# A change to a kernel

A Trainium2 kernel in raw Bass. Each change is traced through the code before it is run; then its result is given, and at the end why.

## The inputs

From the reference program:

~~~python
kernel_name = 'mk_gnn_preln_d2_gnn_r8_896af3'
_drawn_inputs = setup_inputs
def setup_inputs(seed: int=0):
    np.random.seed(seed)
    _w = jnp.asarray
    def _rec_inputs():
        import jax
        import jax.numpy as jnp
        _gk = jax.random.key(seed)
        x = -8.776e-05 + 1 * jax.random.normal(jax.random.fold_in(_gk, 1), (1250, 512), jnp.float32)
        _s = jax.random.randint(jax.random.fold_in(_gk, 2), (20000,), 0, 1250, jnp.int32)
        _d = jax.random.randint(jax.random.fold_in(_gk, 3), (20000,), 0, 1250, jnp.int32)
        _loop = jnp.arange(1250, dtype=jnp.int32)
        src = jnp.concatenate([_s, _d, _loop])
        dst = jnp.concatenate([_d, _s, _loop])
        _o = jnp.argsort(dst, stable=True)
        src = src[_o]
        dst = dst[_o]
        edge_weight = jax.random.uniform(jax.random.fold_in(_gk, 13), (41250,), jnp.float32, 0.0, 0.999998)
        return (x, src, dst, edge_weight)
    x, src, dst, edge_weight = _rec_inputs()
    def _L0_gnn_setup():
        import jax, jax.numpy as jnp
        import numpy as np
        N_NODES = 1250
        N_EDGES = 20000
        D_FEAT = 512
        OUT_CH = 512
        key = jax.random.key(seed)
        k1, k2, k3, k4 = jax.random.split(key, 4)
        x = jax.random.normal(k1, (N_NODES, D_FEAT), dtype=jnp.float32)
        edge_index = jax.random.randint(k2, (N_EDGES, 2), 0, N_NODES, dtype=jnp.int64)
        W = jax.random.normal(k3, (OUT_CH, 2 * D_FEAT), dtype=jnp.float32) / np.sqrt(2 * D_FEAT)
        b = jax.random.normal(k4, (OUT_CH,), dtype=jnp.float32) * 0.01
        return {'x': x, 'edge_index': edge_index, 'num_local_nodes': N_NODES, 'W': W, 'b': b}
    _L0_gnn_all = _L0_gnn_setup()
    _L0_gnn_in = {k: v for k, v in _L0_gnn_all.items() if k in ('W', 'b')}
    del _L0_gnn_all
    def _L1_gnn_setup():
        import jax, jax.numpy as jnp
        import numpy as np
        N_NODES = 12500
        N_EDGES = 50000
        IN_FT = 512
        OUT_FT = 512
        key = jax.random.key(seed)
        k_feat, k_ei, k_ew, k_w, k_a = jax.random.split(key, 5)
        feat = jax.random.normal(k_feat, (N_NODES, IN_FT), dtype=jnp.float32)
        edge_index = jax.random.randint(k_ei, (2, N_EDGES), 0, N_NODES, dtype=jnp.int64)
        edge_weight = jax.random.uniform(k_ew, (N_EDGES,), dtype=jnp.float32)
        bound = float(np.sqrt(6.0 / (IN_FT + OUT_FT)))
        W = jax.random.uniform(k_w, (OUT_FT, IN_FT), dtype=jnp.float32, minval=-bound, maxval=bound)
        alpha = jnp.array(0.25, dtype=jnp.float32)
        return {'feat': feat, 'edge_index': edge_index, 'edge_weight': edge_weight, 'num_nodes': N_NODES, 'W': W, 'alpha': alpha}
    _L1_gnn_all = _L1_gnn_setup()
    _L1_gnn_in = {k: v for k, v in _L1_gnn_all.items() if k in ('W', 'alpha')}
    del _L1_gnn_all
    return {'x': x, 'src': src, 'dst': dst, 'edge_weight': edge_weight, 'L0_gnn_W': _L0_gnn_in['W'], 'L0_gnn_b': _L0_gnn_in['b'], 'L1_gnn_W': _L1_gnn_in['W'], 'L1_gnn_alpha': _L1_gnn_in['alpha']}
def setup_inputs(seed=0):
    import zlib
    import numpy as np
    out = dict(_drawn_inputs(seed))
    spreads = {}
    factors = {'L0_gnn_b': 3.811}
    for name, (base, spread) in spreads.items():
        noise = np.random.default_rng([zlib.crc32(name.encode()), seed]).standard_normal(out[name].shape)
        drawn = base * np.exp(spread * noise) if base else spread * noise
        out[name] = jnp.asarray(drawn.astype(out[name].dtype))
    for name, factor in factors.items():
        out[name] = (out[name] * factor).astype(out[name].dtype)
    return out
~~~

## The kernel

This version passes the check below. Parts that the changes do not touch are left out, as marked.

~~~python
from contextlib import ExitStack
import concourse.bass as bass
from concourse import mybir
ALU = mybir.AluOpType
ACT = mybir.ActivationFunctionType
AX = mybir.AxisListType
F32 = mybir.dt.float32
F32R = mybir.dt.float32r
BF16 = mybir.dt.bfloat16
F16 = mybir.dt.float16
I32 = mybir.dt.int32
U16 = mybir.dt.uint16
P = 128
N = 1250
D = 512
E = 41250
BN = 125
NBLK = N // BN
NBKT = NBLK * NBLK
EROWS = 125
ECOLS = E // EROWS
TILE = 128
GRP = 4
SPREADS = 2
PAIR = 2
# ... lines 26 to 31 left out
NT = MIXC + PURE
AGRP = MGRP + NGRP
# ... lines 34 to 36 left out
TABLE_FIELDS = 2
# ... lines 38 to 42 left out
CHUNK = 66
NCHUNK = ECOLS // CHUNK
PICK = 7
NPICK = -(-NBKT // PICK)
HCOLS = 11
KINDS = ["AADADADADAVDADAADADADAADADADVADAD" * 2] * (NCHUNK - 1) + ["DAADVADADAV" * 6]
PE_COLS = [(k, c) for k in range(NCHUNK) for c in range(CHUNK) if KINDS[k][c] != "D"]
DMA_COLS = [(k, c) for k in range(NCHUNK) for c in range(CHUNK) if KINDS[k][c] == "D"]
FIRST = [sum(at < k for at, _ in PE_COLS) for k in range(NCHUNK + 1)]
ACT_BEFORE = [sum(KINDS[k][c] == "A" for k, c in PE_COLS[:q]) for q in range(len(PE_COLS))]
DVE_BEFORE = [sum(KINDS[k][c] == "V" for k, c in PE_COLS[:q]) for q in range(len(PE_COLS))]
BATCH = 14
BATCHES_OF = [range(k * BATCH, len(DMA_COLS), 2 * BATCH) for k in range(2)]
SENT = [sum(min(BATCH, len(DMA_COLS) - n) for n in BATCHES_OF[k]) for k in range(2)]
# ... lines 57 to 64 stand in the diff
HI_AT, LOW_AT, LO_AT = (19, 23), (23, 26), (27, 29)
UNROLL = 4
TURNS = (NGRP - 4) // UNROLL
REST = 2 + TURNS * UNROLL
KC = D // P
# ... lines 70 to 76 left out
def build(nc, x, src, dst, edge_weight, w0, b0, w1, alpha, out):
    rows_dram = nc.dram_tensor("edge_rows", [2, AGRP, GRP * P], BF16).ap()
    table_dram = nc.dram_tensor("edge_table", [1 + P * NT, TABLE_FIELDS], F32).ap()
    with ExitStack() as top:
        def sb(name, shape, dt, scope=top, side="left"):
            return scope.enter_context(nc.sbuf_tensor(name, shape, dt, side=side))
        def sem(name):
            return top.enter_context(nc.semaphore(name))
# ... lines 85 to 106 left out
        with ExitStack() as early:
            w_in = sb("w_in", [P, KC, 2 * D], F32, early, "right")
            zeros = sb("zeros", [P, NT, TABLE_FIELDS], F32, early, "right")
            def early_sb(name, shape, dt):
                return sb(name, shape, dt, early, "right")
            ones = early_sb("ones", [P, P], F32)
            before = early_sb("before", [P, P], F32)
# ... lines 114 to 118 left out
            zt = early_sb("zt", [EROWS, NBKT], F32)
            tiles_of = early_sb("tiles_of", [EROWS, NBKT], F32)
            tiles_to = early_sb("tiles_to", [EROWS, NBKT], F32)
            tile_base = early_sb("tile_base", [EROWS, NBKT], F32)
            slot_base = early_sb("slot_base", [EROWS, NBKT], F32)
            both = early_sb("both", [EROWS, NMIX], F32)
            own_mix = early_sb("own_mix", [NBKT, NBP * NBLK, 2], F32)
# ... lines 126 to 131 stand in the diff
            by_group = early_sb("by_group", [EROWS, ECOLS // HCOLS, NBLK, HCOLS], BF16)
        scope_ab = ExitStack()
        a_hi = sb("a_hi", [BN, NBLK * D], F32R, scope_ab, "right")
        a_lo = sb("a_lo", [BN, NBLK * D], F32R, scope_ab, "right")
        b_hi = sb("b_hi", [BN, NBLK * D], F32R, scope_ab, "right")
        b_lo = sb("b_lo", [BN, NBLK * D], F32R, scope_ab, "right")
        with ExitStack() as scope:
            def sb1(name, shape, dt, where=scope):
                return sb(name, shape, dt, where)
# ... lines 141 to 153 left out
            with ExitStack() as ranks:
                hot = sb1("hot", [EROWS + 3, NBKT, CHUNK], BF16, ranks)
            with ExitStack() as back:
# ... lines 157 to 159 left out
                started = sb1("started", [NBKT, PURE], F32, back)
                odd = sb1("odd", [P, MIXC], F32, back)
                spare_d = sb1("spare_d", [P, NT], F32, back)
            hot_room = sb1("hot_room", [P, NBKT * CHUNK], BF16)
# ... lines 164 to 178 stand in the diff
            lane = sb1("lane", [EROWS, 2, CHUNK], F32)
            row_no = sb1("row_no", [EROWS, ECOLS], I32)
            mix_no = sb1("mix_no", [EROWS, ECOLS], F32)
# ... lines 182 to 188 stand in the diff
            psum = scope.enter_context(nc.psum_tensor("psum1", [P, 8, 512], F32))
            code_ps = psum[:, 0, 0:NT]
            weight_ps = psum[:, 1, 0:NT]
            hist_ps = psum[0:HCOLS * NBLK, 0, 0:HCOLS * NBLK]
# ... lines 193 to 200 stand in the diff
            dst_in = sem("dst_in")
            weight_in = sem("weight_in")
            x_in = [sem(f"x_in{part}") for part in range(2)]
# ... lines 204 to 221 left out
            base_col = sem("base_col")
            base_out = sem("base_out")
            table_coef = sem("table_coef")
            started_ready = sem("started_ready")
            tables_ps = sem("tables_ps")
            counted = sem("counted")
# ... lines 228 to 234 stand in the diff
            slot_bases = sem("slot_bases")
            rows_in = sem("rows_in")
            hot_made = sem("hot_made")
            prefixed = sem("prefixed")
            planes_clear = sem("planes_clear")
            picked = sem("picked")
# ... lines 241 to 256 left out
            ones_row_r = sem("ones_row_r")
# ... lines 258 to 266 left out
            with nc.Block() as block:
                @block.sync
                def _(sp):
                    for rows in SPLIT:
                        sp.dma_start(src_i[rows], src.rearrange("(p c) -> p c", p=EROWS)[rows]).then_inc(src_in, 16)
                    def load_x(part):
                        for rows in SPLIT:
                            sp.dma_start(S[rows, X_PARTS[part]],
                                         x.rearrange("(b p) d -> p b d", p=BN)[rows, X_PARTS[part]]).then_inc(x_in[part], 16)
                    load_x(0)
                    sp.dma_start(bias_row[:], b0.rearrange("(a d) -> a d", a=1)).then_inc(small_in, 16)
# ... lines 278 to 297 stand in the diff
                    sp.dma_start(raw.rearrange("p t f -> p (t f)"),
                                 table_dram[1:1 + P * NT].rearrange("(p t) f -> p (t f)", p=P)).then_inc(table_in, 16)
                    sp.wait_ge(table_in, 16)
                    sp.wait_ge(small_in, 32)
                @block.gpsimd
                def _(pool):
                    steps = [0]
                    def own(ins):
                        steps[0] += 1
                        ins.then_inc(pool_own, 1)
                        pool.wait_ge(pool_own, steps[0])
# ... lines 309 to 311 left out
                    pool.affine_select(out=ident[:], in_=ones[:], compare_op=ALU.is_equal, fill=0.0, base=0,
                                       pattern=[[-1, P]], channel_multiplier=1).then_inc(consts, 1)
                    own(pool.affine_select(out=before[:], in_=ones[:], compare_op=ALU.is_gt, fill=0.0, base=0,
                                           pattern=[[1, P]], channel_multiplier=-1))
                    pool.affine_select(out=before[:], in_=before[:], compare_op=ALU.is_gt, fill=1.0, base=EROWS,
                                       pattern=[[0, P]], channel_multiplier=-1).then_inc(consts, 1)
                    pool.memset(zeros[:], 0.0).then_inc(cleared, 1)
# ... lines 319 to 331 stand in the diff
                    own(pool.tensor_scalar(t3, t2, -MAGIC, -float(NBLK), ALU.add, ALU.mult))
                    own(pool.tensor_tensor(t1, n_bkt, t3, ALU.add))
                    own(pool.tensor_scalar(t2, t1, -1.0, 1.0, ALU.mult, ALU.add))
                    own(pool.tensor_scalar(src_start, t2, 0.0, None, ALU.max))
                    pool.tensor_scalar(dst_coef, src_start, -float(NBLK), 1.0, ALU.mult, ALU.add).then_inc(table_coef, 1)
                    pool.wait_ge(pairs_ready, 1)
                    pair_of, part, upper_bits = blk_a[:, 1, :], local[:, 1, :], local[:, 0, :]
# ... lines 339 to 346 left out
                    pool.tensor_scalar(fields[:].bitcast(I32)[:, :, CODE_AT], upper_bits, 65536.0, None,
                                       ALU.mult).then_inc(code_ready, 1)
# ... lines 349 to 352 left out
                    pool.tensor_tensor(fields[:, :, CODE_AT + 2], weight[:], fields[:, :, CODE_AT + 1],
                                       ALU.subtract).then_inc(fields_ready, 1)
# ... lines 355 to 357 left out
                    for r in range(2):
                        pool.dma_start(bias_r[r:r + 1, :], bias_part[r][:]).then_inc(bias_in, 16)
# ... lines 360 to 375 left out
                def _(dve):
                    steps = [0]
                    def own(ins):
                        steps[0] += 1
                        ins.then_inc(vstep, 1)
                        dve.wait_ge(vstep, steps[0])
                    def hot_of_block(k, s):
                        cols = slice(k * CHUNK, (k + 1) * CHUNK)
# ... lines 384 to 402 stand in the diff
                        dve.wait_ge(prefixed, n + 1)
                        half = PICK * (g % 2) if k == 0 else 0
                        if g == 0:
                            dve.wait_ge(planes_clear, k + 1)
                        elif k == 0:
                            dve.wait_ge(picked, n - 1)
                        else:
                            dve.wait_ge(picked, n)
                        dve.copy_predicated(planes[:, half:half + nb, :].rearrange("p b c -> p (b c)"),
                                            hot[0:EROWS, g * PICK:g * PICK + nb, :].rearrange("p b c -> p (b c)").bitcast(U16),
                                            psum[0:EROWS, 3 + n % 3, 0:nb * CHUNK]).then_inc(picked, 1)
                    def slots(k):
                        cols = slice(k * CHUNK, (k + 1) * CHUNK)
                        quotient, upper, whole, after = (planes[:, i, :] for i in range(4))
                        tile, at = tile_no[:, k % 2, :], lane[:, k % 2, :]
                        dve.wait_ge(picked, (k + 1) * NPICK)
# ... lines 419 to 432 left out
                    def column(q):
# ... lines 434 to 442 left out
                        else:
                            shape = [EROWS, PIECES, TILE]
                            dve.scalar_tensor_tensor(out=lane_piece[r][:], in0=iota[0:EROWS, 0:TILE].unsqueeze(1).to_broadcast(shape),
                                                     scalar=lane[:, k % 2, at:at + 1],
                                                     in1=fields[:, c, PIECE_AT:PIECE_AT + PIECES].unsqueeze(2).to_broadcast(shape),
                                                     op0=ALU.is_equal, op1=ALU.mult).then_inc(dve_pieces, 1)
                    def moment(b, stage):
# ... lines 450 to 459 left out
                        if stage == 3:
                            dve.scalar_tensor_tensor(out=shift[0:BN, b:b + 1], in0=mv[:, b, 0:1], scalar=-1.0,
                                                     in1=rstd[0:BN, b:b + 1], op0=ALU.mult, op1=ALU.mult).then_inc(moments, 1)
                    def low_of_h(b):
                        dve.wait_ge(hT_hi, b + 1)
                        dve.tensor_tensor(h1T[1][:, :, 0:BN], turn_ps, h1T[0][:, :, 0:BN].bitcast(F32),
                                          ALU.subtract).then_inc(hT_lo, 1)
# ... lines 467 to 497 left out
                    dve.tensor_tensor(spread_sum[:], same_blk[:].unsqueeze(2).to_broadcast(shape),
                                      by_col[:].unsqueeze(1).to_broadcast(shape), ALU.mult).then_inc(spread_done, 1)
# ... lines 500 to 520 left out
                    own(dve.scalar_tensor_tensor(out=start, in0=pair_b, scalar=float(PAIR), in1=first_of_blk,
                                                 op0=ALU.mult, op1=ALU.subtract))
                    by_blk = tile_base.rearrange("p (s d) -> p s d", s=NBLK)
                    dve.tensor_tensor(by_blk, zt.rearrange("p (s d) -> p s d", s=NBLK),
                                      start.unsqueeze(2).to_broadcast([EROWS, NBLK, NBLK]), ALU.add).then_inc(base_ready, 1)
                    dve.wait_ge(base_ready, 1)
                    dve.tensor_scalar(slot_p[:, :, 0], base_p[:, :, 0], float(TILE), None, ALU.mult)
                    dve.scalar_tensor_tensor(out=slot_p[:, :, 1], in0=base_p[:, :, 0], scalar=float(TILE),
# ... lines 529 to 538 stand in the diff
                    for s in range(6, NBLK):
                        hot_of_block(0, s)
                        if s < 8:
                            moment(0, s - 6)
                    for g in range(NPICK):
# ... lines 544 to 547 left out
                    dve.wait_ge(base_col, 1)
                    dve.tensor_copy(col_base, base_col_ps).then_inc(base_out, 1)
# ... lines 550 to 552 left out
                    for k in range(NCHUNK):
                        for i in range(FIRST[k + 1] - FIRST[k]):
# ... lines 555 to 557 left out
                            if 0 < b < NBLK and stage in MOMENTS_AT:
                                moment(b, MOMENTS_AT.index(stage))
                            b, stage = divmod(q - REST_AT, STEP)
                            if stage == 0 and 0 <= b < NBLK:
                                low_of_h(b)
                            if k + 1 < NCHUNK:
                                if i < NBLK:
# ... lines 565 to 572 stand in the diff
                                if i == SLOTS_AT:
                                    slots(k + 1)
                                    dve.wait_ge(slots_ready, k + 2)
                            elif i == 0:
                                dve.wait_ge(base_out, 1)
                                dve.tensor_scalar(started[:], iota[0:NBKT, MIXC:NT], col_base, None, ALU.is_ge).then_inc(started_ready, 1)
# ... lines 579 to 588 left out
                    dve.tensor_scalar(local_s[:], upper, -float(SHIFT_S - 1), 0.0, ALU.add, ALU.max)
                    own(dve.scalar_tensor_tensor(out=local_d[:, 0:MIXC], in0=odd[:], scalar=1.0, in1=local_d[:, 0:MIXC],
                                                 op0=ALU.add, op1=ALU.mult))
# ... lines 592 to 613 stand in the diff
                                  hot[:, g * PICK:g * PICK + nb, :].rearrange("p b c -> p (b c)"),
                                  start=True, stop=True).then_inc(prefixed, 1)
                    def place(q):
# ... lines 617 to 622 left out
                        for f in range(PIECES):
                            mm = pe.matmul(code_ps if f == 0 else weight_ps, lane_piece[r][:, f, :], hot_tile[r][:],
                                           start=(q == 0 and f < 2), stop=True, skip_group_check=True)
                        mm.then_inc(placed, 1)
                    def turn_w(i):
                        if i >= 2:
                            pe.wait_ge(w_lo, i - 1)
                        for o in range(KC):
                            mm = pe.matmul(psum[:, 6 + i % 2, o * P:(o + 1) * P], w_in[:, o, i * P:(i + 1) * P], ident[:],
                                           start=(o == 0), stop=(o == KC - 1), skip_group_check=True)
                        mm.then_inc(w_ps, 1)
                    def low_w(i):
# ... lines 635 to 648 stand in the diff
                            pe.wait_ge(hT_lo, b)
                        for c in range(KC):
                            mm = pe.transpose(turn_ps[:, c, :], h1[:, c * P:(c + 1) * P], ident[0:BN, 0:BN])
                        mm.then_inc(h_ps, 1)
                    def product(b, m, c):
                        ps = psum[0:BN, AB_BANK[m], :]
                        if c == 0:
                            if b == 0 and m == 0:
                                pe.wait_ge(w_lo, 2 * KC)
                                pe.wait_ge(ones_row_r, 1)
# ... lines 659 to 666 left out
                        mm = pe.matmul(ps, h1T[1][:, c, 0:BN], w0T[0][:, m * KC + c, :], start=False, stop=(c == KC - 1))
                        if c == KC - 1:
                            mm.then_inc(ab_ps, 1)
                    def low(b, m):
                        pe.wait_ge(ab_hi_out, b * 2 + m + 1)
                        pe.matmul(psum[0:BN, AB_BANK[m], :], minus_ident[0:BN, 0:BN],
                                  (a_hi, b_hi)[m][:, b * D:(b + 1) * D], start=False, stop=True,
                                  skip_group_check=True).then_inc(ab_low, 1)
                    pe.wait_ge(digits_ready, 2 * NBLK)
                    pe.wait_ge(grouped, 1)
                    for g in range(ECOLS // HCOLS):
                        cols = slice(g * HCOLS, (g + 1) * HCOLS)
# ... lines 679 to 701 stand in the diff
                            q = FIRST[k] + i
                            place(q)
                            for b in range(NBLK):
                                stage = q - b * STEP
                                if stage == TURN_AT:
                                    turn_h(b)
                                if PRODUCT_AT <= stage < PRODUCT_AT + 2 * KC:
                                    product(b, (stage - PRODUCT_AT) // KC, (stage - PRODUCT_AT) % KC)
# ... lines 710 to 718 stand in the diff
                            elif i == 6:
                                pe.wait_ge(started_ready, 1)
                                pe.wait_ge(table_coef, 1)
                                pe.matmul(psum[0:1, 3, 0:PURE], dst_coef, started[:], start=True, stop=True)
                                pe.matmul(psum[0:1, 4, 0:PURE], all_one, started[:], start=True, stop=True)
                                pe.matmul(psum[0:1, 5, 0:PURE // PAIR], src_start, started[:, 0:PURE:PAIR],
                                          start=True, stop=True).then_inc(tables_ps, 1)
                @block.scalar
# ... lines 727 to 742 stand in the diff
                            return
                        r = q % RING
                        c = k * CHUNK + at
                        act.wait_ge(col_hot, ACT_BEFORE[q] + 1)
                        for f in range(PIECES):
                            ins = act.activation(lane_piece[r][:, f, :], hot_lane[r][:], ACT.Copy,
                                                 scale=fields[:, c, PIECE_AT + f:PIECE_AT + f + 1])
                        ins.then_inc(act_pieces, 1)
# ... lines 751 to 753 left out
                    def out_of_psum(b, m, part, done):
                        act.copy((a_hi, b_hi, a_lo, b_lo)[2 * part + m][:, b * D:(b + 1) * D],
                                 psum[0:BN, AB_BANK[m], :]).then_inc(done, 1)
# ... lines 757 to 764 left out
                    act.copy(before_b[:], before[:]).then_inc(act_own, 1)
                    act.mul(minus_ident[:], ident[:], -1.0).then_inc(act_own, 1)
                    for v in range(NBLK):
                        act.wait_ge(digits_ready, v + 1)
                        ins = act.copy(by_group[:, :, v, :], dig_s[:, v, :].rearrange("p (g c) -> p g c", c=HCOLS))
                    ins.then_inc(grouped, 1)
# ... lines 771 to 773 left out
                    def turned_weights(pair):
                        for i in (2 * pair, 2 * pair + 1):
                            act.wait_ge(w_ps, i + 1)
                            act.copy(w0T[0][:, i, :], psum[:, 6 + i % 2, :]).then_inc(w_hi, 1)
                        for i in (2 * pair, 2 * pair + 1):
# ... lines 779 to 801 stand in the diff
                                    deviation(b)
                                if stage == NORMAL_AT:
                                    act.wait_ge(moments, 4 * b + 4)
                                    normal(b)
                                if stage == ROUND_AT:
                                    act.wait_ge(h_ps, b + 1)
                                    act.copy(h1T[0][:, :, 0:BN], turn_ps).then_inc(hT_hi, 1)
# ... lines 809 to 826 left out
        M = sb("M", [BN, NBKT, BN], F32, scope_m)
# ... lines 828 to 843 left out
        edge_ps = [psum_scope.enter_context(nc.psum_tensor(f"edge_ps{k}", [P, D], F32)) for k in range(GRP)]
        node_ps = [psum_scope.enter_context(nc.psum_tensor(f"node_ps{k}", [BN, D], F32)) for k in range(2)]
        m_ps = [psum_scope.enter_context(nc.psum_tensor(f"m_ps{h}", [BN, PAIR, 2, OHW], F32)) for h in range(2)]
# ... lines 847 to 882 left out
        psum = tail.enter_context(nc.psum_tensor("psum3", [P, 8, 512], F32))
# ... lines 884 to 913 left out
        with nc.Block() as block:
            @block.sync
            def _(sp):
                for f, row in enumerate((row_d, row_s)):
                    sp.wait_ge(rows_out, f + 1)
                    sp.dma_start(rows_dram[f], row[:]).then_inc(rows_stored[f], 16)
                for g in range(1, AGRP):
                    for f in range(2):
                        k = (g - 1) % SPREADS * 2 + f
                        if g == 1:
                            sp.wait_ge(rows_stored[f], 16)
                        if g == 2 and f == 0:
                            sp.wait_ge(first_spread, 2)
                        if g > SPREADS:
                            had = g - SPREADS
                            sp.wait_ge(squared, squares_before(had) + (f + 1 if had < NGRP else 3 - f))
                        at = row_of(g)
                        sp.dma_start(spread[k][:], rows_dram[f, at:at + 1, :].to_broadcast([BN, GRP * P])).then_inc(spread_in[k], 16)
                sp.wait_ge(edge_ready, PURE + NMIX)
                sp.dma_start(w1_in[:], w1.rearrange("(o p) i -> p o i", p=P)).then_inc(w1_loaded, 16)
                for b in range(NBLK):
                    sp.wait_ge(out_ready, b + 1)
                    for rows in SPLIT:
                        sp.dma_start(out[b * BN:(b + 1) * BN, :][rows], result[b % 2][rows]).then_inc(stored[b % 2], 16)
                for k in range(2):
                    sp.wait_ge(stored[k], 32 * (NBLK // 2))
            @block.gpsimd
            def _(pool):
# ... lines 942 to 947 left out
                def weigh(g, k, h, first=False):
# ... lines 949 to 952 left out
                    for f, part in enumerate((weight_h[:].bitcast(F32), weight_l)):
                        pool.tensor_tensor(hot_w[h][:, :, f, :], hot_d[k][:, 0, h * PAIR:(h + 1) * PAIR, :],
                                           part[:, bass.ds(g * GRP + (MIXC + h * PAIR), PAIR)].unsqueeze(2)
                                           .to_broadcast([P, PAIR, OHW]), ALU.mult).then_inc(hots_w, 1)
                def add_weights(g, h, first=False):
                    at = offsets(g, h)
                    pool.wait_ge(m_joined, g * 2 + h + 1)
                    for j in range(PAIR):
# ... lines 961 to 964 left out
                        part = M.rearrange("p b n -> p (b n)")[:, bass.ds(at[j], BN)]
                        pool.tensor_tensor(part, part, pair_w[h][:, j, 0, 0:BN], ALU.add).then_inc(m_added, 1)
# ... lines 967 to 979 left out
                def weigh_mixed(m):
# ... lines 981 to 988 left out
                    for f, part in enumerate((weight_h[:].bitcast(F32), weight_l)):
                        pool.tensor_tensor(hot_w[h][:, f], hot_d[(NGRP + u) % 2][:, :, j, :],
                                           part[:, m:m + 1].unsqueeze(2).to_broadcast([P, 2, OHW]), ALU.mult).then_inc(mix_weighed, 1)
# ... lines 992 to 997 left out
            def _(pe):
# ... lines 999 to 1004 left out
                def weights(g, k, h, first=False):
                    pe.wait_ge(hots_w, g * 4 + 2 * h + 2)
                    if not first:
                        pe.wait_ge(m_copied, g * 2 + h - 1)
                    for j in range(PAIR):
                        mm = pe.matmul(m_ps[h][:, j], hot_s[k][:, h * PAIR + j, 0:BN], hot_w[h][:, j], start=True, stop=True)
                    mm.then_inc(m_ready, 1)
# ... lines 1012 to 1047 left out
                for f, local in enumerate((local_d, local_s)):
                    for j in range(GRP):
                        mm = pe.transpose(edge_ps[f][0:AGRP, j * P:(j + 1) * P], local[:, j:NT:GRP], ident[:])
                    mm.then_inc(rows_ps, 1)
# ... lines 1052 to 1070 left out
                def edges_mixed(m):
# ... lines 1072 to 1077 left out
                    first, second, source = (slice(b * D, (b + 1) * D) for b in (2 * p, 2 * p + 1, s))
# ... lines 1079 to 1096 left out
                def weights_mixed(m):
# ... lines 1098 to 1104 left out
                    for f in range(2):
                        mm = pe.matmul(m_ps[h][:, 0], hot_s[k][:, j, 0:BN], hot_w[h][:, f], start=f == 0, stop=f == 1)
                    mm.then_inc(mix_ps, 1)
# ... lines 1108 to 1123 left out
                def turn_h(b):
# ... lines 1125 to 1127 left out
                    for c in range(KC):
                        mm = pe.transpose(psum[:, 4 + b % 2, c * BN:(c + 1) * BN], h2[b % 2][:, c * P:(c + 1) * P],
                                          ident[0:BN, 0:BN])
                    mm.then_inc(h2_ps, 1)
                def turn_w1(i):
                    for o in range(KC):
                        mm = pe.transpose(psum[:, i, o * P:(o + 1) * P], w1_in[:, o, i * P:(i + 1) * P], ident[:])
                    mm.then_inc(w1_ps, 1)
# ... lines 1136 to 1145 left out
                for b in range(NBLK):
# ... lines 1147 to 1153 left out
                    for c in range(KC):
                        if b == 0:
                            pe.wait_ge(w1_lo, c + 1)
                        mm = product(psum[0:BN, 6 + b % 2, :], [part[:, c, 0:BN] for part in h2T[b % 2]],
                                     [part[:, c, :] for part in w1T], c == 0, c == KC - 1)
                    mm.then_inc(g_ps, 1)
                for d in range(NBLK):
# ... lines 1161 to 1163 left out
                    for s in range(NBLK):
                        if d == 0:
                            pe.wait_ge(g_lo, s + 1)
                        mm = product(psum[0:BN, d % 8, :], [part[:, s, 0:BN] for part in M_d[d % 2]],
                                     [part[:, s, :] for part in G], s == 0, s == NBLK - 1)
                    mm.then_inc(out_ps, 1)
            @block.scalar
            def _(act):
# ... lines 1172 to 1177 left out
                def one_hot_of(n, hot):
                    act.wait_ge(squared, n)
                    act.activation(hot[:], square[:], ACT.Relu, bias=1.0, scale=-1.0).then_inc(turned, 1)
                def copy_weights(g, h, first=False):
# ... lines 1182 to 1184 left out
                    act.copy(pair_w[h][:], m_ps[h][:]).then_inc(m_copied, 1)
# ... lines 1186 to 1204 left out
                def next_mixed(v, j):
                    g = NGRP + v
                    n, pair, turn = squares_before(g), (g - 1) % SPREADS * 2, (g - 1) // SPREADS
# ... lines 1208 to 1496 left out
~~~

## The check

Each version is built for the chip and then run in the instruction-level simulator with its race detector on. The run must end, and the outputs must be finite and agree with the reference within bounds. A version can fail by a data race, a semaphore race, a deadlock, NaN or inf, wrong values, a read of memory that it has not written, or a refusal by the build. The simulator fills memory that was never written with NaN and refuses most reads of bytes that still belong to an earlier tile. The race detector takes semaphore waits and drains, with what follows from them, as order. Queue order serves between TensorE's matmuls and transposes, except in the row-tile case below; on another engine it does not order a compute instruction's write after an earlier compute instruction's read, whatever the distance. It also counts as data races, when nothing orders them, two engines on one PSUM bank and 32-partition quadrant, reads included; two matmuls from different row tiles of one tiling mode into one bank and quadrant; and two Pool instructions in which different Q7 cores both read or both write the same 16 partitions, the cores being counted from each operand's start partition. A wait on an engine's compute instruction covers its earlier compute instructions. Most reads of SBUF or PSUM bytes last written under another tensor's name are refused, padding included.

## Change 1, to the kernel above

~~~diff
--- before.py
+++ after.py
@@ -57,8 +57,6 @@
 SPLIT = (slice(0, 112), slice(112, BN))
 X_PARTS = (slice(0, 2), slice(2, NBLK))
 BASES_AT, PREFIX_AT, PICK_AT, SLOTS_AT = 4, 9, 14, 30
-WEIGHTS_AMONG = [1, 2, 4, 5, 7, 8, 10, 11]
-COUNT_BACK, COPY_BACK = 7, 3
 STEP = 16
 MOMENTS_AT, STD_AT = (2, 3, 11, 12), 4
 NORMAL_AT, TURN_AT, ROUND_AT, REST_AT, PRODUCT_AT = 2, 5, 8, 12, 13
@@ -126,6 +124,9 @@
             base_up = early_sb("base_up", [NBKT, CHUNK], BF16)
             blk_small = early_sb("blk_small", [EROWS, 6, NBLK], F32)
             ones_row = early_sb("ones_row", [EROWS, NBKT], F32)
+            first_two = early_sb("first_two", [P, P], F32)
+            keep = early_sb("keep", [NBKT, ECOLS], BF16)
+            counts_out = early_sb("counts_out", [NBLK, NCHUNK, NBLK, CHUNK], BF16)
             own_base = early_sb("own_base", [NBKT, NBKT], F32)
             bias_row = early_sb("bias_row", [1, D], F32)
             bias_part = [sb(f"bias_{part}", [1, D], F32R, early, "right") for part in ("hi", "lo")]
@@ -164,15 +165,13 @@
             weight_all = raw[:, :, W_AT]
             iota = sb1("iota", [P, NT + 1], F32)
             minus_ident = sb1("minus_ident", [P, P], F32R)
-            ones_r = sb1("ones_r", [2, P], F32R)
+            ones_r = sb1("ones_r", [P, P], F32R)
             before_b = sb1("before_b", [P, P], BF16)
-            keep = sb1("keep", [NBKT, CHUNK + 1], BF16)
-            counts_out = sb1("counts_out", [NBLK, NBLK, CHUNK], BF16)
-            counts = sb1("counts", [NBKT, CHUNK + 2], BF16)
-            running = [sb1(f"running{k}", [NBKT, CHUNK + 1], F32) for k in range(2)]
-            base_hi = sb1("base_hi", [NBKT, CHUNK], BF16)
-            base_lo = sb1("base_lo", [NBKT, CHUNK], BF16)
-            bases_at = sb1("bases_at", [NBKT, 2], F32)
+            counts = sb1("counts", [NBKT, ECOLS], BF16)
+            running = sb1("running", [NBKT, ECOLS + 1], F32)
+            base_hi = sb1("base_hi", [NBKT, ECOLS], BF16)
+            base_lo = sb1("base_lo", [NBKT, ECOLS], BF16)
+            mix_at = sb1("mix_at", [NBKT, 1], F32)
             planes = sb1("planes", [EROWS, 2 * PICK, CHUNK], F32)
             slot = sb1("slot", [EROWS, CHUNK], F32)
             tile_no = sb1("tile_no", [EROWS, 2, CHUNK], F32)
@@ -182,7 +181,7 @@
             in_mix = sb1("in_mix", [EROWS, CHUNK], BF16)
             bkt_small = sb1("bkt_small", [NBKT, 8], F32)
             w0T = [sb1(f"w0T_{part}", [P, 2 * KC, D], F32R) for part in ("hi", "lo")]
-            bias_r = sb1("bias_r", [2, D], F32R)
+            bias_r = sb1("bias_r", [P, D], F32R)
             n_bkt, t1, t2, t3, src_start, col_base, dst_coef, all_one = (bkt_small[:, i:i + 1] for i in range(8))
             h1 = sb1("h1", [BN, D], F32)
             h1T = [sb1(f"h1T_{part}", [P, KC, BN + 1], F32R) for part in ("hi", "lo")]
@@ -193,8 +192,9 @@
             total_ps = psum[0:EROWS, 1, 0:NBKT]
             base_col_ps = psum[0:NBKT, 1, 128:129]
             HALF = CHUNK // 2
+            COUNT_BANKS = ((4, 5), (0, 2), (6, 7), (4, 5), (0, 2))
             def count_ps(k):
-                return [psum[0:NBLK, bank, 0:HALF * NBLK] for bank in ((0, 2) if k == 1 else (4, 5))]
+                return [psum[0:NBLK, bank, 0:HALF * NBLK] for bank in COUNT_BANKS[k]]
             turn_ps = psum[:, 2, 0:KC * BN].rearrange("p (c n) -> p c n", c=KC)
             AB_BANK = (7, 6)
             src_in = sem("src_in")
@@ -228,7 +228,7 @@
             count_out = sem("count_out")
             scan_step = sem("scan_step")
             base_rows = sem("base_rows")
-            counts_in = sem("counts_in")
+            counts_in = [sem("first_counts_in"), sem("counts_in")]
             upper_row = sem("upper_row")
             mix_bases = sem("mix_bases")
             upper_in = sem("upper_in")
@@ -278,20 +278,23 @@
                     sp.dma_start(alpha_t[:], alpha.rearrange("(a d) -> a d", a=1).to_broadcast([P, 1])).then_inc(small_in, 16)
                     def counts_by_bucket(k):
                         sp.wait_ge(count_out, k + 1)
-                        if k > 0:
-                            sp.wait_ge(scan_step, k)
-                        sp.dma_start(counts[:, 2:CHUNK + 2], counts_out[:]).then_inc(counts_in, 16)
+                        sp.dma_start(counts[:, k * CHUNK:(k + 1) * CHUNK], counts_out[:, k]).then_inc(counts_in[min(k, 1)], 16)
+                    def rows_of_bases(k):
+                        for r, part in enumerate((base_hi, base_lo)):
+                            sp.wait_ge(base_rows, 2 * min(k, 1) + r + 1)
+                            if k > 0 and r == 0:
+                                sp.wait_ge(picked, k * NPICK)
+                            sp.dma_start(hot[EROWS + r:EROWS + r + 1], part[:, k * CHUNK:(k + 1) * CHUNK]).then_inc(rows_in, 16)
                     counts_by_bucket(0)
-                    for k in range(NCHUNK):
-                        for r, part in enumerate((base_hi, base_lo)):
-                            sp.wait_ge(base_rows, 2 * k + r + 1)
-                            sp.dma_start(hot[EROWS + r:EROWS + r + 1], part[:]).then_inc(rows_in, 16)
-                        if k == 0:
-                            sp.wait_ge(upper_row, 1)
-                            sp.dma_start(hot[EROWS + 2:EROWS + 3], base_up[:]).then_inc(upper_in, 16)
-                            load_x(1)
-                        if k + 1 < NCHUNK:
-                            counts_by_bucket(k + 1)
+                    counts_by_bucket(1)
+                    rows_of_bases(0)
+                    sp.wait_ge(upper_row, 1)
+                    sp.dma_start(hot[EROWS + 2:EROWS + 3], base_up[:]).then_inc(upper_in, 16)
+                    for k in range(2, NCHUNK):
+                        counts_by_bucket(k)
+                    load_x(1)
+                    for k in range(1, NCHUNK):
+                        rows_of_bases(k)
                     for k in range(2):
                         sp.wait_ge(scattered[k], 16 * SENT[k])
                     sp.wait_ge(slots_ready, NCHUNK)
@@ -319,13 +322,16 @@
                     pool.wait_ge(cleared, 1)
                     pool.dma_start(table_dram[1:1 + P * NT].rearrange("(p t) f -> p (t f)", p=P),
                                    zeros.rearrange("p t f -> p (t f)")).then_inc(cleared_dram, 16)
-                    pool.memset(counts[:, 0:2], 0.0)
                     pool.memset(keep[:], 1.0).then_inc(consts, 1)
                     own(pool.iota(n_bkt, [[0, 1]], base=0, channel_multiplier=1,
                                   allow_small_or_imprecise_dtypes=True))
                     pool.iota(minus_no[:], [[0, 1]], base=-1, channel_multiplier=-1,
                               allow_small_or_imprecise_dtypes=True).then_inc(consts, 1)
-                    pool.tensor_copy(ones_r[:], ones[0:2, :]).then_inc(ones_row_r, 1)
+                    own(pool.memset(first_two[:], 1.0))
+                    own(pool.affine_select(out=first_two[:], in_=first_two[:], compare_op=ALU.is_gt, fill=0.0, base=2,
+                                           pattern=[[0, P]], channel_multiplier=-1))
+                    pool.tensor_copy(ones_r[:], first_two[:]).then_inc(ones_row_r, 1)
+                    own(pool.tensor_copy(bias_r[:], zeros.rearrange("p t f -> p (t f)")[:, 0:D]))
                     own(pool.memset(all_one, 1.0))
                     own(pool.tensor_scalar(t1, n_bkt, -(NBLK - 1) / 2, 1.0 / NBLK, ALU.add, ALU.mult))
                     own(pool.tensor_scalar(t2, t1, MAGIC, None, ALU.add))
@@ -384,19 +390,17 @@
                         dve.tensor_tensor(hot[0:EROWS, s * NBLK:(s + 1) * NBLK, :], dig_d[:, :, cols],
                                           dig_s[:, s, cols].unsqueeze(1).to_broadcast([EROWS, NBLK, CHUNK]),
                                           ALU.mult).then_inc(hot_made, 1)
-                    def bases(k):
-                        dve.wait_ge(counts_in, 16 * (k + 1))
-                        start = bases_at[:, 0:1] if k == 0 else running[(k - 1) % 2][:, CHUNK:CHUNK + 1]
-                        if k > 0:
-                            dve.wait_ge(scan_step, k)
-                        dve.tensor_tensor_scan(running[k % 2][:], keep[:], counts[:, 1:CHUNK + 2], start, ALU.mult,
-                                               ALU.add).then_inc(scan_step, 1)
-                        if k > 0:
-                            dve.wait_ge(rows_in, 32 * k)
-                        dve.wait_ge(scan_step, k + 1)
-                        dve.tensor_copy(base_hi[:], running[k % 2][:, 0:CHUNK]).then_inc(base_rows, 1)
-                        dve.wait_ge(base_rows, 2 * k + 1)
-                        dve.tensor_tensor(base_lo[:], running[k % 2][:, 0:CHUNK], base_hi[:], ALU.subtract).then_inc(base_rows, 1)
+                    def bases(part):
+                        first, last = (0, CHUNK) if part == 0 else (CHUNK, ECOLS)
+                        cols = slice(first, last)
+                        dve.wait_ge(counts_in[part], 16 if part == 0 else 16 * (NCHUNK - 1))
+                        dve.tensor_tensor_scan(running[:, first + 1:last + 1], keep[:, cols], counts[:, cols],
+                                               running[:, first:first + 1], ALU.mult, ALU.add).then_inc(scan_step, 1)
+                        dve.wait_ge(scan_step, part + 1)
+                        dve.tensor_copy(base_hi[:, cols], running[:, cols]).then_inc(base_rows, 1)
+                        dve.wait_ge(base_rows, 2 * part + 1)
+                        dve.tensor_tensor(base_lo[:, cols], running[:, cols], base_hi[:, cols],
+                                          ALU.subtract).then_inc(base_rows, 1)
                     def pick(k, g):
                         n = k * NPICK + g
                         nb = min(PICK, NBKT - g * PICK)
@@ -529,10 +533,10 @@
                                              in1=total_p[:, :, 0], op0=ALU.mult, op1=ALU.add).then_inc(slot_bases, 1)
                     dve.wait_ge(slot_bases, 1)
                     dve.scalar_tensor_tensor(out=own_base[:], in0=slot_base[0:NBKT, :], scalar=1.0, in1=ident[0:NBKT, 0:NBKT],
-                                             op0=ALU.mult, op1=ALU.mult, accum_out=bases_at[:, 0:1]).then_inc(mix_bases, 1)
+                                             op0=ALU.mult, op1=ALU.mult, accum_out=running[:, 0:1]).then_inc(mix_bases, 1)
                     dve.scalar_tensor_tensor(out=own_mix[:], in0=base_p[0:NBKT, :, 1:2].to_broadcast([NBKT, NMIX, 2]), scalar=1.0,
                                              in1=ident[0:NBKT, 0:NBKT].rearrange("p (q k) -> p q k", k=2),
-                                             op0=ALU.mult, op1=ALU.mult, accum_out=bases_at[:, 1:2]).then_inc(mix_bases, 1)
+                                             op0=ALU.mult, op1=ALU.mult, accum_out=mix_at[:]).then_inc(mix_bases, 1)
                     dve.wait_ge(consts, 5)
                     dve.wait_ge(mix_bases, 1)
                     bases(0)
@@ -565,8 +569,8 @@
                                     hot_of_block(k + 1, i)
                                 if i == NBLK:
                                     dve.memset(planes[:, 0:PICK, :], 0.0).then_inc(planes_clear, 1)
-                                if i == BASES_AT:
-                                    bases(k + 1)
+                                if k == 0 and i == BASES_AT:
+                                    bases(1)
                                 for g in range(NPICK):
                                     if i == PICK_AT + g:
                                         pick(k + 1, g)
@@ -592,22 +596,23 @@
                     dve.tensor_scalar(local_o[:], local_d[:, 0:MIXC], -1.0, None, ALU.mult)
                 @block.tensor
                 def _(pe):
-                    def count(k, cols):
-                        for c in cols:
-                            if c == 0 and k > 1:
-                                pe.wait_ge(picked, k * NPICK)
+                    def count(k):
+                        if k > 2:
+                            pe.wait_ge(count_out, k - 2)
+                        for c in range(CHUNK):
                             at = k * CHUNK + c
                             mm = pe.matmul(count_ps(k)[c // HALF][:, (c % HALF) * NBLK:(c % HALF + 1) * NBLK],
                                            dig_s[:, :, at], dig_d[:, :, at], start=True, stop=True)
-                        if CHUNK - 1 in cols:
-                            mm.then_inc(counted, 1)
+                        mm.then_inc(counted, 1)
                     def prefix(k, g):
                         n = k * NPICK + g
                         nb = min(PICK, NBKT - g * PICK)
+                        pe.wait_ge(hot_made, k * NBLK + -(-(g * PICK + nb) // NBLK))
                         if g == 0:
-                            pe.wait_ge(hot_made, (k + 1) * NBLK)
                             pe.wait_ge(rows_in, 32 * (k + 1))
                             pe.wait_ge(upper_in, 16)
+                            if k == 0:
+                                pe.wait_ge(count_out, 4)
                         if n >= 3:
                             pe.wait_ge(picked, n - 2)
                         pe.matmul(psum[0:EROWS, 3 + n % 3, 0:nb * CHUNK], before_b[0:EROWS + 3, 0:EROWS],
@@ -635,14 +640,9 @@
                         pe.wait_ge(w_hi, i + 1)
                         pe.matmul(psum[:, 6 + i % 2, :], minus_ident[:], w0T[0][:, i, :], start=False, stop=True,
                                   skip_group_check=True).then_inc(w_low, 1)
-                    def weights(pair):
-                        for i in (2 * pair, 2 * pair + 1):
-                            turn_w(i)
-                        for i in (2 * pair, 2 * pair + 1):
-                            low_w(i)
                     def weights_part(n):
                         pair, part = divmod(n, 4)
-                        (turn_w, turn_w, low_w, low_w)[part](2 * (pair + 2) + part % 2)
+                        (turn_w, turn_w, low_w, low_w)[part](2 * pair + part % 2)
                     def turn_h(b):
                         pe.wait_ge(h_ready, b + 1)
                         if b >= 1:
@@ -679,23 +679,23 @@
                         mm = pe.matmul(hist_ps, by_group[:, g].rearrange("p s c -> p (s c)"), dig_d[:, :, cols],
                                        start=(g == 0), stop=(g == ECOLS // HCOLS - 1))
                     mm.then_inc(hist_done, 1)
-                    count(0, range(CHUNK))
+                    count(0)
                     pe.wait_ge(spread_done, 1)
                     pe.matmul(total_ps, ones[0:HCOLS * NBLK, 0:EROWS], spread_sum.rearrange("p s d -> p (s d)"),
                               start=True, stop=True).then_inc(totals, 1)
-                    count(1, range(CHUNK))
+                    for k in range(1, NCHUNK):
+                        count(k)
+                    pe.wait_ge(slot_bases, 1)
+                    pe.matmul(base_col_ps, tile_base[0:1, :], ones[0:1, 0:1], start=True, stop=True).then_inc(base_col, 1)
                     pe.wait_ge(w_loaded, 16)
                     pe.wait_ge(act_own, 2)
-                    weights(0)
-                    pe.wait_ge(slot_bases, 1)
-                    pe.matmul(base_col_ps, tile_base[0:1, :], ones[0:1, 0:1], start=True, stop=True).then_inc(base_col, 1)
-                    weights(1)
+                    pe.wait_ge(count_out, 3)
                     for g in range(NPICK):
                         prefix(0, g)
-                        if g in WEIGHTS_AMONG:
-                            weights_part(WEIGHTS_AMONG.index(g))
+                        weights_part(g)
+                    weights_part(NPICK)
                     pe.wait_ge(base_out, 1)
-                    pe.wait_ge(count_out, 2)
+                    pe.wait_ge(count_out, NCHUNK)
                     for k in range(NCHUNK):
                         last = FIRST[k + 1] - FIRST[k] - 1
                         for i in range(last + 1):
@@ -710,9 +710,6 @@
                                 for m in range(2):
                                     if stage == LOW_AT[m]:
                                         low(b, m)
-                            part = i - last + COUNT_BACK
-                            if k + 2 < NCHUNK and 0 <= part < 3:
-                                count(k + 2, range(CHUNK // 3 * part, CHUNK // 3 * (part + 1)))
                             if k + 1 < NCHUNK:
                                 if PREFIX_AT <= i < PREFIX_AT + NPICK:
                                     prefix(k + 1, i - PREFIX_AT)
@@ -727,16 +724,10 @@
                 def _(act):
                     def copy_counts(k):
                         act.wait_ge(counted, k + 1)
-                        if k > 0:
-                            act.wait_ge(counts_in, 16 * k)
-                        if k == 1:
-                            for h in range(2):
-                                ins = act.copy(counts_out[:, :, h * HALF:(h + 1) * HALF],
-                                               count_ps(k)[h].rearrange("s (c d) -> s d c", d=NBLK))
-                            ins.then_inc(count_out, 1)
-                            return
-                        act.copy(counts_out.rearrange("s d (h c) -> s d h c", h=2),
-                                 psum[0:NBLK, 4:6, 0:HALF * NBLK].rearrange("s h (c d) -> s d h c", d=NBLK)).then_inc(count_out, 1)
+                        for h in range(2):
+                            ins = act.copy(counts_out[:, k, :, h * HALF:(h + 1) * HALF],
+                                           count_ps(k)[h].rearrange("s (c d) -> s d c", d=NBLK))
+                        ins.then_inc(count_out, 1)
                     def pieces(q):
                         k, at = PE_COLS[q]
                         if KINDS[k][at] != "A":
@@ -779,23 +770,21 @@
                             act.wait_ge(w_low, i + 1)
                             act.copy(w0T[1][:, i, :], psum[:, 6 + i % 2, :]).then_inc(w_lo, 1)
                     act.wait_ge(act_own, 2)
-                    copy_counts(0)
-                    turned_weights(0)
+                    for k in range(3):
+                        copy_counts(k)
                     act.wait_ge(mix_bases, 2)
-                    act.activation(base_up[:], bases_at[:, 1:2].to_broadcast([NBKT, CHUNK]), ACT.Copy,
+                    act.activation(base_up[:], mix_at[:].to_broadcast([NBKT, CHUNK]), ACT.Copy,
                                    bias=-float(MID_TILE) * UPPER, scale=UPPER).then_inc(upper_row, 1)
-                    turned_weights(1)
-                    copy_counts(1)
+                    for k in range(3, NCHUNK):
+                        copy_counts(k)
                     deviation(0)
-                    turned_weights(2)
-                    turned_weights(3)
+                    for pair in range(KC):
+                        turned_weights(pair)
                     act.wait_ge(cleared_dram, 16)
                     for k in range(NCHUNK):
                         for i in range(FIRST[k + 1] - FIRST[k]):
                             q = FIRST[k] + i
                             pieces(q)
-                            if k + 2 < NCHUNK and i == FIRST[k + 1] - FIRST[k] - 1 - COPY_BACK:
-                                copy_counts(k + 2)
                             for b in range(NBLK):
                                 stage = q - b * STEP
                                 if stage + STEP == STD_AT and b > 0:
~~~

### Trace

1. Hunks in order.
 - Constants: `WEIGHTS_AMONG`, `COUNT_BACK`, `COPY_BACK` go.
 - Early scope (right side) gains `first_two`, `keep` [100,330], `counts_out` [10,5,10,66].
 - Left side: `counts`, `base_hi`, `base_lo` get 330 columns; `running` becomes one [100,331] tensor; `mix_at` replaces a column of `bases_at`; `ones_r` and `bias_r` span 128 partitions.
 - `COUNT_BANKS` gives chunks banks (4,5),(0,2),(6,7),(4,5),(0,2).
 - `counts_in` splits in two.
 - SP: count DMAs and base rows are reordered.
 - Pool: new fills for `ones_r`, `bias_r`; `counts` memset gone.
 - DVE: `bases` runs twice; `accum_out` goes to `running[:, 0:1]` and `mix_at`.
 - PE: all counts go first; `prefix` waits on partial `hot_made`; weights are interleaved one part per prefix.
 - ACT: copies of chunks 0-2, `base_up`, chunks 3-4, `deviation(0)`, then all weights.

2. Constants: ECOLS=330, NCHUNK=5, HALF=33, so one count half is 330 fp32, inside a bank. NPICK=ceil(100/7)=15.

3. Count banks. count(0) writes 4,5; count(1) writes 0,2 after `pe.wait_ge(spread_done, 1)`. Bank 0 held `hist_ps`; the DVE read of it feeds the spread sum, so that wait covers it. count(2) writes untouched 6,7. count(3) waits `count_out` ≥ 1, which is copy 0 of banks 4,5. count(4) waits ≥ 2, which is copy 1 of banks 0,2. Only `copy_counts` increments `count_out`, in order, so each value names one copy. No engine shares a bank unordered here.

4. Who uses those banks next? Weights use 6,7 after `pe.wait_ge(count_out, 3)`. prefix(0,0) waits `count_out` ≥ 4, so banks 4,5 are free before n=1 and n=2 write them. `place` (0,1) and `turn_ps` (2) come after `pe.wait_ge(count_out, NCHUNK)`. `base_col_ps` in bank 1 waits `slot_bases`, after the DVE reads of the totals; `place` in bank 1 waits `base_out`. Closed.

5. Can the waits form a ring? PE reaches count(4) needing two ACT copies, which need only `counted` 1, 2 and the early `act_own`. ACT then waits `mix_bases` 2: DVE needs totals, issued by PE before count(1). ACT copies 3, 4 need `counted` 4, 5, which PE gives before any prefix. SP: counts 0 (`count_out` 1), counts 1 (2), rows 0 (`base_rows` 1, 2, needing `counts_in[0]`=16), `upper_row` (ACT after `mix_bases`), counts 2-4 (`count_out` 3-5), `load_x(1)`. None depends on a prefix. `deviation(0)` needs the block-0 moments, issued at s=6, 7 before the picks; its body is not printed, but x block 0 is in `load_x(0)`. No ring found.

6. Weights: `weights_part(n)` for n=0..14 plus 15 gives 16 parts, pairs 0-3. n=0,1 turn 0,1; n=2 is low_w(0), waiting `w_hi` 1; n=3 low_w(1). n=4 turn_w(2) waits `w_lo` 1. n=15 is low_w(7), waiting `w_hi` 8. ACT's `turned_weights(0)` does hi 0, 1, then low 0, 1, matching that order. Does the DVE block a prefix that ACT needs? prefix(0,g) waits `picked` ≥ g-2, and a later DVE moment may wait for `deviation(0)`, which ACT issues before the weights. Closed. Accumulation: no other matmul writes 6,7 between a turn and its low part, so `start=False` adds as wanted.

7. Partial `hot_made`. g=0: columns 0-6, wait k·10+1; g=1: up to 14, wait 2; g=7: 49-55, wait 6; g=14: 98-99, wait 10. Block s writes buckets 10s..10s+9, so every read is covered. The still running writes touch other buckets.

8. Scan values. Formerly a leading zero count made `running[0]` the start. Now `running[:,0]` is the accumulator output itself, and the scan writes 1..66 from counts 0..65: column j holds start plus counts before j. `base_hi[:, 0:66]` reads `running[:, 0:66]`: same values. Part 1 starts at column 66, written by scan 0 and waited by `scan_step` 1; it writes 67..330, last column 330 of 331. The initial read of column 0 follows `dve.wait_ge(mix_bases, 1)`. The VectorE same-engine read-after-write warned of by the Trainium skill (VectorE: DVE Perf Modes) is thus waited for each time; `base_rows` 1 and 3 cover `base_hi` before `base_lo`. `keep` is filled before `consts` reaches 5; the removed memset carried no increment, so the count stands.

9. DMA counting. `counts_in[0]` has one DMA, waited at 16; `counts_in[1]` has four, waited at 64, the full total, so partial completions cannot satisfy it. Each writes its own 66 columns from its own `counts_out[:, k]`, hence the removed waits before ACT reuse guard nothing any more. Shapes: 10×10×66 into 100×66, source partitions still in dim 0. Bucket s·10+d matches the [s,d] source order.

10. Hot rows. rows_of_bases(k>0) first waits `picked` k·15; each pick followed its prefix, so PE is finished with rows 125,126. `base_rows` ≥ 3, 4 cover columns 66..329. prefix(k,0) waits `rows_in` 32(k+1): k=1 64, k=4 160, the exact total issued by then since the next pair needs the picks. Does DVE's part-1 write to `base_hi` meet the chunk-0 row DMA? Columns 66+ against 0-65, disjoint. `odd` and `spare_d` alias hot rows 125+, but the last rows were waited by PE prefix(4,0), then by picks.

11. Bias. `first_two`: 2-p > 0 only for p=0,1, so rows 0,1 are ones and the rest zeros; each step is `own`-waited. `bias_r` is zeroed from `zeros`: NT must be at least 256, and 41250 edges in 128-edge tiles need over 322. The `own` wait precedes the Pool-issued DMAs of rows 0,1. All 128 rows are finite; full-height operands add zero. The bias matmul is not printed; either slice gives the same sum.

12. Early tiles alias `a_hi` and its fellows. `keep` and `counts_out` are last read by bases(1) and by DMAs waited in bases(1), at DVE k=0, i=4. `a_hi` is first written after block 0's product, whose `h1T[1]` operand comes from `low_of_h(0)` at q=12, later on DVE with `hT_lo`. `first_two` is ordered by `ones_row_r`. The Pool read of `zeros` precedes the bias DMAs, whose data the product uses; that wait's line is not printed, though the Pool fields needed by `place` are also later in Pool order. `w_in` ends before `w_lo` 8. Ordered.

13. Space: left growth is 524 + 788 + 1056, less 134 + 1320 and small terms, about 0.9 KiB; a full total cannot be formed. The early side gains about 7.6 KiB, under tiles later replaced by 80 KiB.

14. No fault follows from the printed lines. The riskiest new access is the PSUM reuse of banks 4,5 by prefix(0,1) and prefix(0,2) after count(3), closed by `pe.wait_ge(count_out, 4)`; next is `keep` under `a_lo`, closed through `hT_lo`. Residual risk lies in space and unprinted waits. The forecast is a pass.

Verdict before the run: it passes the check (chance of passing: 86 in 100).

### Result

The version passed the check. It also gave the right result on a Trainium2 chip.

## Why change 1 passed

A near version failed with a semaphore race:

~~~text
SemaphoreRace: DVE (I-698) waits for semaphore $132 counts_in >= 16, which can be met by SP (I-59) (incremented it to 16) and also by SP (I-61) (incremented it to 32): on hardware the wait may pass after either.
~~~

From that version to this one:

~~~diff
--- before.py
+++ after.py
@@ -229,5 +229,5 @@
             scan_step = sem("scan_step")
             base_rows = sem("base_rows")
-            counts_in = sem("counts_in")
+            counts_in = [sem("first_counts_in"), sem("counts_in")]
             upper_row = sem("upper_row")
             mix_bases = sem("mix_bases")
@@ -279,5 +279,5 @@
                     def counts_by_bucket(k):
                         sp.wait_ge(count_out, k + 1)
-                        sp.dma_start(counts[:, k * CHUNK:(k + 1) * CHUNK], counts_out[:, k]).then_inc(counts_in, 16)
+                        sp.dma_start(counts[:, k * CHUNK:(k + 1) * CHUNK], counts_out[:, k]).then_inc(counts_in[min(k, 1)], 16)
                     def rows_of_bases(k):
                         for r, part in enumerate((base_hi, base_lo)):
@@ -394,5 +394,5 @@
                         first, last = (0, CHUNK) if part == 0 else (CHUNK, ECOLS)
                         cols = slice(first, last)
-                        dve.wait_ge(counts_in, 16 if part == 0 else 16 * NCHUNK)
+                        dve.wait_ge(counts_in[part], 16 if part == 0 else 16 * (NCHUNK - 1))
                         dve.tensor_tensor_scan(running[:, first + 1:last + 1], keep[:, cols], counts[:, cols],
                                                running[:, first:first + 1], ALU.mult, ALU.add).then_inc(scan_step, 1)
~~~

The easiest place to break was the count handshake. The old SP code waited `sp.wait_ge(scan_step, k)` before each later count DMA, so the first count DMA had been consumed before the next was issued. The change drops that wait. SP now issues `counts_by_bucket(0)` and `counts_by_bucket(1)` with only `sp.wait_ge(count_out, k + 1)` between them, and ACT can satisfy both while DVE has not yet passed its first wait.

In the near version both DMAs incremented one `counts_in`. The message says that the DVE wait for 16 can be met by SP I-59 (to 16) and by I-61 (to 32). The Trainium skill's DMA page gives the chip's reason: engines finish independently, so a later DMA's increments can fill the count while part of the first is still missing.

The passing version uses `counts_in[min(k, 1)]`. The first semaphore has one DMA and is waited at 16. The second has four and is waited at `16 * (NCHUNK - 1)` = 64, their full total, so no subset can meet the wait. The rule comes from the message and that page. The scan of columns 0..65 thus starts only after the first DMA has landed, and the scan of 66..329 after the other four. The version also gave the right result on the chip.

The trace in hindsight. Step 9 decided it: one DMA waited at 16, four waited at 64, "the full total". It did not spell out that the dropped waits (`scan_step` on SP, `counts_in` on ACT) together with the new SP order are what opened a shared semaphore to the race, and step 14 ranked the reuse of banks 4 and 5 as riskier.

Step 3 (the DVE read of bank 0), step 6 (`deviation(0)`), step 10 (`odd` and `spare_d`), step 11 (the bias matmul) and step 12 (the wait on `bias_in`) rested partly on left-out lines. The pass settles the space doubt in step 13 and, for the simulator, those unprinted orders; the chip run shows a right result but proves no order.

To carry over. When a change drops the consumer wait between DMAs that share a semaphore, check every wait on it: each increment that a wait does not count must be ordered after that wait or after the increments that it counts. Where neither holds, let the wait ask for the full total, or give it a semaphore of its own.
